# A change to a kernel

A Trainium2 kernel in raw Bass. Each change is traced through the code before it is run; then its result is given, and at the end why.

## The inputs

From the reference program:

~~~python
kernel_name = 'mk_decoder_postln_d1_seqx_r8_82f4a5'
~~~

The reference program's inputs, by name, type and shape:

~~~text
x: float32 [16, 64, 512]
ctx_4096: float32 [16, 64, 512]
pos_BxS2: int32 [16, 64]
mask_BxSxS2_ik0: int32 [16, 64, 64]
L0_attn_Wq: float32 [512, 512]
L0_attn_Wk: float32 [512, 128]
L0_attn_Wv: float32 [512, 128]
L0_attn_Wo: float32 [512, 512]
L0_xattn_Wq: float32 [512, 4096]
L0_xattn_Wk: float32 [512, 1024]
L0_xattn_Wv: float32 [512, 1024]
L0_xattn_Wo: float32 [4096, 512]
L0_ffn_weight: float32 [512, 512]
L0_ffn_bias: float32 [512]
L0_ffn_centroids: float32 [64, 512]
L0_ffn_assignments: int32 [512]
~~~

## The kernel

This version passes the check below. Parts that the changes do not touch are left out, as marked.

~~~python
from contextlib import ExitStack
import concourse.bass as bass
from concourse import mybir
F32 = mybir.dt.float32
F32R = mybir.dt.float32r
I32 = mybir.dt.int32
ALU = mybir.AluOpType
ACT = mybir.ActivationFunctionType
AX = mybir.AxisListType
P = 128
B, S, E = 16, 64, 512
T = B * S // P
EC = E // P
# ... lines 14 to 17 left out
H2, G2, D2 = 32, 8, 128
HG = H2 // G2
SCALE2 = 1.0 / D2 ** 0.5
NEG2 = -1e9 * D2 ** 0.5
UN = 4
U = G2 * UN
NC = 64
# ... lines 25 to 31 left out
def decoder_layer(nc, x, ctx_in, pos, mask, w1q, w1k, w1v, w1o, w2q, w2k, w2v, w2o,
                  fw, fbias, fcent, fassign, c_ident, c_causal, c_rope1, c_rope2, out):
    stack = ExitStack()
    with stack:
        def sb(name, n, dt=F32, p=P):
            return stack.enter_context(nc.sbuf_tensor(name, [p, n], dt))
        def sem(name):
            return stack.enter_context(nc.semaphore(name))
        arena_r = sb("arena_r", 8192 + 25088, F32R)
        arena_f = sb("arena_f", 5120 + 4096 + 1024 + 6784)
        ident = sb("ident", P)
# ... lines 43 to 47 left out
        class Carver:
            def __init__(self, arena, at):
                self.arena, self.at = arena, at
            def take(self, n):
                v = self.arena[:, self.at:self.at + n]
                self.at += n
                return v
        def parts(carver, n):
            return [carver.take(n), carver.take(n)]
        def cut(ap, **kw):
            names = list(kw)
            return ap.rearrange(f"p ({' '.join(names)}) -> p {' '.join(names)}", **kw)
# ... lines 60 to 63 left out
        raw = f.take(5120)
        res = cut(f.take(T * E), t=T, n=E)
        cs = cut(f.take(T * P), t=T, n=P)
        f1, f2, f3 = (Carver(arena_f, f.at) for _ in range(3))
# ... lines 68 to 77 left out
        x_st = f1.take(E)
        t1q, t2q = f1.take(E), f1.take(E)
        t1k, t2k = f1.take(KV1), f1.take(KV1)
        v_raw = f1.take(KV1)
        v_st = cut(f1.take(2 * G1 * D1), b=2, j=4, x=2 * D1)
        sc1 = [f1.take(512), f1.take(512)]
        p1 = [f1.take(512) for _ in range(4)]
        x1n = f1.take(E)
        w1_raw = cut(raw[:, 0:EC * (E + 2 * KV1)], c=EC, n=E + 2 * KV1)
        w1out_raw = cut(raw[:, EC * (E + 2 * KV1):5120], c=HG, n=E)
        r3.at = r2.at
        w2q_s = [cut(v, c=EC, j=2, f=2, n=P) for v in parts(r2, EC * HG * D2)]
        w2kv_s = [cut(v, c=EC, n=2 * D2) for v in parts(r2, EC * 2 * D2)]
        w2o_s = [cut(v, h=HG, n=E) for v in parts(r2, HG * E)]
        qT2 = [cut(v, j=2, b=4, h=2, q=S) for v in parts(r2, HG * 2 * P)]
        cT = [cut(v, c=EC, n=B * S) for v in parts(r2, EC * B * S)]
        kT2 = cut(r2.take(4 * P), i=2, n=2 * P)
        v2 = [[cut(v, i=2, n=D2) for v in parts(r2, 2 * D2)] for _ in range(2)]
        pT2 = [cut(v, i=2, n=2 * P) for v in parts(r2, 4 * P)]
        at2 = [cut(v, h=HG, n=2 * P) for v in parts(r2, HG * 2 * P)]
        u1q, u2q = (cut(f2.take(1024), f=2, j=2, n=2 * P) for _ in range(2))
# ... lines 99 to 107 stand in the diff
        fwT = [cut(v, c=EC, n=E) for v in parts(r3, EC * E)]
        fcT = [cut(v, c=EC, n=NC) for v in parts(r3, EC * NC)]
        masked = [f3.take(E), f3.take(E)]
        fw_raw = cut(raw[:, 0:2048], c=EC, n=E)
        fc_raw = raw[0:NC, 2048:2560]
        bias_b = raw[:, 2560:3072]
        onehot = raw[0:NC, 3072:3584]
        row_sel = raw[:, 3584:4096]
        dots_T = [m[0:NC, :] for m in masked]
        assign_f = raw[0:NC, 4096:4608]
        dots = raw[:, 4608:5120]
# ... lines 119 to 133 left out
        banks = [psum(f"bank{i}")[:] for i in range(4)]
        s_banks = psum("s_bank", 1024)[:]
# ... lines 136 to 141 stand in the diff
        d_ident, d_w1o, d_x, d_const, d_res = sem("d_ident"), sem("d_w1o"), sem("d_x"), sem("d_const"), sem("d_res")
        d_pos, d_cs = sem("d_pos"), sem("d_cs")
        d_mask, d_ctx, d_v = sem("d_mask"), [sem("d_ctx0"), sem("d_ctx1")], sem("d_v")
        d_w2q, d_w2kv, d_w2o = sem("d_w2q"), sem("d_w2kv"), sem("d_w2o")
        d_fw, d_fc, d_out = sem("d_fw"), sem("d_fc"), sem("d_out")
        s_w1h, s_w1l, s_init, s_dinit = sem("s_w1h"), sem("s_w1l"), sem("s_init"), sem("s_dinit")
        s_w1oh, s_w1ol = sem("s_w1oh"), sem("s_w1ol")
        s_gate = sem("s_gate")
        s_xT, s_xh, s_xl = sem("s_xT"), sem("s_xh"), sem("s_xl")
        s_q, s_kv = sem("s_q"), sem("s_kv")
        s_rq, s_rk, s_qs, s_ks = sem("s_rq"), sem("s_rk"), sem("s_qs"), sem("s_ks")
        s_qh, s_ql, s_kh, s_kl = sem("s_qh"), sem("s_ql"), sem("s_kh"), sem("s_kl")
        s_vr, s_vh, s_vl = sem("s_vr"), sem("s_vh"), sem("s_vl")
        s_qk, s_qke = sem("s_qk"), sem("s_qke")
        s_s, s_cp, s_mx, s_sub = sem("s_s"), sem("s_cp"), sem("s_mx"), sem("s_sub")
        s_ex, s_sum, s_rc, s_pn = sem("s_ex"), sem("s_sum"), sem("s_rc"), sem("s_pn")
        s_pt, s_ph, s_pl = sem("s_pt"), sem("s_ph"), sem("s_pl")
        s_pv, s_ah, s_al, s_wo = sem("s_pv"), sem("s_ah"), sem("s_al"), sem("s_wo")
# ... lines 160 to 166 stand in the diff
        c_q, c_kv, c_rq, c_rk, c_qs, c_ks = (sem(n) for n in ("c_q", "c_kv", "c_rq", "c_rk", "c_qs", "c_ks"))
        c_vh, c_vl, c_kt, c_kh, c_kl, c_qh, c_ql = (
            sem(n) for n in ("c_vh", "c_vl", "c_kt", "c_kh", "c_kl", "c_qh", "c_ql"))
        c_s, c_cr, c_ad, c_cp, c_mx, c_sub, c_ex = (
            sem(n) for n in ("c_s", "c_cr", "c_ad", "c_cp", "c_mx", "c_sub", "c_ex"))
        c_sum, c_rc, c_pn, c_pt, c_ph, c_pl = (sem(n) for n in ("c_sum", "c_rc", "c_pn", "c_pt", "c_ph", "c_pl"))
        c_pv, c_ah, c_al, c_wo, c_acc = (sem(n) for n in ("c_pv", "c_ah", "c_al", "c_wo", "c_acc"))
        f_wT, f_wh, f_wl, f_st, f_var, f_pow, f_xn, f_hit = (
            sem(n) for n in ("f_wT", "f_wh", "f_wl", "f_st", "f_var", "f_pow", "f_xn", "f_hit"))
        f_sel, f_m, f_r, f_nm = sem("f_sel"), sem("f_m"), sem("f_r"), sem("f_nm")
        f_xT, f_xh, f_xl, f_dots, f_dense, f_dn = (
            sem(n) for n in ("f_xT", "f_xh", "f_xl", "f_dots", "f_dense", "f_dn"))
        f_half, f_halfc = sem("f_half"), sem("f_halfc")
        f_v, f_cnt, f_rs, f_ex, f_y, f_g = (sem(n) for n in ("f_v", "f_cnt", "f_rs", "f_ex", "f_y", "f_g"))
        PASSES = ((0, 0), (0, 1), (1, 0))
        def is_unit(u):
            return u < U if isinstance(u, int) else True
        def starts_with(u):
            return isinstance(u, int) and u == 0
        def turns_ctx(u):
            return isinstance(u, int) and u < UN
# ... lines 188 to 193 left out
        def f32(ap):
            return ap.bitcast(F32)
# ... lines 196 to 201 left out
        def _(sp):
# ... lines 203 to 208 left out
            sp.dma_start(ident[:], c_ident).then_inc(d_ident, 16)
            sp.dma_start(pos_i[:], pos).then_inc(d_pos, 16)
            for w, at in ((w1k, E), (w1v, E + KV1)):
                sp.dma_start(w1_raw[:, :, at:at + KV1], w.rearrange("(c p) n -> p c n", p=P)).then_inc(d_w1kv, 16)
            sp.dma_start(rope1[:], c_rope1).then_inc(d_const, 16)
            sp.dma_start(causal[:], c_causal).then_inc(d_const, 16)
            w1o_v = w1o.rearrange("(g h d) n -> g d h n", g=G1, h=HG)
# ... lines 216 to 222 left out
            def stage_v(t, first):
                sp.wait_ge(s_vr, t + 1)
                if not first:
# ... lines 226 to 229 left out
                                     v_raw[S * b:S * b + S].rearrange("p (j x) -> p j x", x=2 * D1)
                                     [:, :, D1 * h:D1 * h + D1]).then_inc(d_v, 16)
# ... lines 232 to 237 stand in the diff
            wq_v = w2q.rearrange("(c p) n -> p c n", p=P)
            wk_v = w2k.rearrange("(c p) n -> p c n", p=P)
            wv_v = w2v.rearrange("(c p) n -> p c n", p=P)
            def load_q(g):
                sp.dma_start(w2q_raw, wq_v[:, :, bass.ds(g * HG * D2, HG * D2)]).then_inc(d_w2q, 16)
# ... lines 243 to 245 left out
            def load_o(g):
                sp.dma_start(w2o_raw, w2o[bass.ds(g * HG * D2, HG * D2), :].rearrange("(h p) n -> p h n", p=P)
                             ).then_inc(d_w2o, 16)
# ... lines 249 to 271 stand in the diff
                    load_kv(g + 1)
                elif c == 1:
                    sp.wait_ge(c_wol, 4 * g + 4)
                    load_q(g + 1)
# ... lines 276 to 284 stand in the diff
            stage_v(T - 2, False)
# ... lines 286 to 296 stand in the diff
                for c in range(UN):
                    slot(UN * g + c, g, c)
            for u in range(U - UN, U - 2):
# ... lines 300 to 306 stand in the diff
            sp.wait_ge(c_cp, U - 2)
            sp.dma_start(assign_i, fassign.rearrange("(o n) -> o n", o=1).broadcast_to([NC, E])).then_inc(d_fc, 16)
# ... lines 309 to 314 left out
        def _(pe):
            def product(bank, lhs, rhs, chunks):
                for c in range(chunks):
                    for n, (a, b) in enumerate(PASSES):
                        mm = pe.matmul(bank, lhs(a, c), rhs(b, c), start=(c == 0 and n == 0),
                                       stop=(c == chunks - 1 and n == 2))
                return mm
            TX, BQ, BKV, TR, SB, BO = banks[0], banks[1], banks[2], banks[3:5], banks[5:7], banks[7]
            def a_stage(t):
                pe.wait_ge(d_x, 16 * (t + 1))
                for c in range(EC):
                    mm = pe.transpose(BQ[:, c * P:(c + 1) * P], x_st[:, c * P:(c + 1) * P], ident[:])
                mm.then_inc(s_xT, 1)
            def b_stage(t, first):
                pe.wait_ge(s_xl, t + 1)
                for c in range(EC):
                    if first:
                        pe.wait_ge(s_w1l, c + 1)
                    for n, (a, b) in enumerate(PASSES):
                        mm = pe.matmul(BQ[:], xt[a][:, c, :], w1[b][:, c, 0:E], start=(c == 0 and n == 0),
                                       stop=(c == EC - 1 and n == 2))
                mm.then_inc(s_q, 1)
            def kv_stage(t, first):
                if first:
                    pe.wait_ge(s_w1l, EC + 1)
# ... lines 340 to 345 stand in the diff
                    pe.wait_ge(s_pl, 4 * v + u - 1)
                pe.wait_ge(s_pn, 4 * v + u + 1)
                for i in range(4):
                    mm = pe.transpose(TR[u % 2][:, i * P:(i + 1) * P], p1[u][:, i * P:(i + 1) * P], ident[:])
                mm.then_inc(s_pt, 1)
            def pv_stage(v, half_, first):
                if half_ == 0:
                    pe.wait_ge(s_vl, v + 1)
                    if not first:
                        pe.wait_ge(s_al, v)
                pe.wait_ge(s_pl, 4 * v + 2 * half_ + 2)
                for j in range(2 * half_, 2 * half_ + 2):
                    for n, (a, k) in enumerate(PASSES):
                        for b in range(2):
                            mm = pe.matmul(BO[:, 2 * P * b:2 * P * (b + 1)], vpad[a][:, b, j * P:(j + 1) * P],
# ... lines 361 to 363 left out
                if half_ == 1:
                    mm.then_inc(s_pv, 1)
            QK = (TX, TR[0], TR[1])
            def qk_stage(t, first):
# ... lines 368 to 370 left out
                for j, (kind, n) in enumerate((("q", 0), ("q", 1), ("k", 0), ("q", 2), ("q", 3), ("k", 1))):
                    if j == 2:
                        pe.wait_ge(s_kl, t + 1)
                    if j >= 3:
                        pe.wait_ge(s_qke, 6 * t + j - 2)
                    elif j > 0 and not first:
                        pe.wait_ge(s_pl, 4 * t - 2 + j)
                    for i in range(4):
                        m = 4 * n + i
                        src = f32(stack_q[:, 2 * m:2 * m + 2, :].rearrange("p h r -> p (h r)")) \
                            if kind == "q" else f32(stack_k[:, m, :])
                        mm = pe.transpose(QK[j % 3][:, i * P:(i + 1) * P], src, ident[:])
                    mm.then_inc(s_qk, 1)
            def wo_stage(v, t, first):
                pe.wait_ge(s_al, v + 1)
                if first:
                    pe.wait_ge(s_w1ol, HG)
                if t is None:
                    pe.wait_ge(s_res, v)
                else:
                    pe.wait_ge(s_qke, 6 * t + 4)
                product(TX[:], lambda a, c: at1[a][:, c, :, :].rearrange("p b q -> p (b q)"),
                        lambda b, c: w1out[b][:, 2 * (c % 2) + c // 2, :], 4).then_inc(s_wo, 1)
            def s_stage(t, units, first):
                even, odd = units
                pe.wait_ge(s_qke, 6 * t + 3 + 3 * (even // 2))
                if even >= 2 or not first:
                    pe.wait_ge(s_cp, 4 * t + odd - 1)
                for i in range(4):
                    g = 4 * (even // 2) + i
                    for b in range(2):
                        for u in units:
                            rows = slice(S * (u % 2), S * (u % 2) + S)
                            mm = pe.matmul(SB[u % 2][:, (4 * b + i) * S:(4 * b + i + 1) * S],
                                           qT1[rows, b, 2 * g:2 * g + 2, :].rearrange("p j q -> p (j q)"),
                                           kT1[rows, g, b * S:(b + 1) * S], start=True, stop=True)
                            if i == 3 and b == 1:
                                mm.then_inc(s_s, 1)
            def x1_stage(w, i, bank=BKV):
# ... lines 410 to 413 left out
                for c in range(EC):
                    mm = pe.transpose(bank[:, c * P:(c + 1) * P], x1n[:, c * P:(c + 1) * P], ident[:])
# ... lines 416 to 424 stand in the diff
                start = not old
                b_stage(i, start)
                if old:
                    pt_stage(v, 0)
                    pt_stage(v, 1)
                if old:
                    pe.wait_ge(s_cp, 4 * i)
                kv_stage(i, start)
# ... lines 433 to 445 stand in the diff
                    pv_stage(v, 0, not oldest)
# ... lines 447 to 452 stand in the diff
            BQ2, BKV2, TR2, BS2, BO2 = banks[0:2], banks[2], banks[3], banks[4:6], banks[6:8]
            def q_proj(c, j, f):
# ... lines 455 to 472 left out
            def ctx_turn(t):
                pe.wait_ge(d_ctx[t % 2], 16 * (t // 2) + 16)
# ... lines 475 to 509 stand in the diff
                                       start=(h == 0 and n == 0), stop=(h == HG - 1 and n == 2))
                mm.then_inc(c_wo, 1)
            def scores(u, first):
# ... lines 513 to 519 stand in the diff
                        high, low_ = (w[:, h, b].rearrange("p h q -> p (h q)") for w in qT2)
                        pe.matmul(BS2[h][:, at:at + 2 * S], high, kT2[:, :, b * S:(b + 1) * S],
                                  start=True, stop=False, skip_group_check=True)
                        mm = pe.matmul(BS2[h][:, at + S:at + 2 * S], low_, kT2[:, 0, b * S:(b + 1) * S],
                                       start=False, stop=True, skip_group_check=True)
                mm.then_inc(c_s, 1)
            def slot(u, g, c):
                c1, g1 = (c + 1) % UN, g + (c + 1) // UN
                c2, g2 = (c + 2) % UN, g + (c + 2) // UN
                q_next, kv_next = is_unit(u + 2), is_unit(u + 1)
                first = starts_with(u)
                if turns_ctx(u + 1):
                    pe.wait_ge(c_rk, u + 1)
                    pe.wait_ge(c_vl, u + 1)
                    ctx_turn(2 * c1)
                    pe.wait_ge(c_kl, u + 1)
                    ctx_turn(2 * c1 + 1)
                if not first:
                    out_proj(u - 1, 1)
                if q_next:
                    pe.wait_ge(c_wql, 4 * g2 + 4)
                    q_pair(u + 2, c2, 0)
                if kv_next:
                    pe.wait_ge(c_wkl, 2 * g1 + 2)
                    kv_pair(u + 1, c1)
                p_turn(u)
                if q_next:
                    pe.wait_ge(c_rq, 2 * u + 4)
                    q_proj(c2, 1, 0)
                pv(u, c, first)
                if q_next:
                    q_proj(c2, 1, 1).then_inc(c_q, 1)
                if kv_next:
                    k_turn(u + 1, False)
                pe.wait_ge(c_wol, 4 * g + 4)
                out_proj(u, 0)
                if kv_next:
                    scores(u + 1, False)
# ... lines 558 to 611 left out
            WT = (banks[0], banks[1], banks[2], banks[4])
            pe.wait_ge(d_fw, 16)
            pe.wait_ge(c_rq, 2 * U)
            pe.wait_ge(c_rk, U)
            pe.wait_ge(c_vl, U)
            for c in range(EC):
                if c == 3:
                    pe.wait_ge(c_ad, U)
                for j in range(EC):
                    mm = pe.transpose(WT[c][:, j * P:(j + 1) * P], fw_raw[:, j, c * P:(c + 1) * P], ident[:])
                mm.then_inc(f_wT, 1)
            pe.wait_ge(d_fc, 16 * 3)
            pe.wait_ge(f_wl, 1)
            for c in range(EC):
                mm = pe.transpose(banks[0][:, c * NC:(c + 1) * NC], fc_raw[:, c * P:(c + 1) * P], ident[0:NC, 0:NC])
            mm.then_inc(f_wT, 1)
            p_turn(v)
            def x3_turn(t):
                pe.wait_ge(f_xn, t + 1)
                if t < 2:
                    pe.wait_ge(f_wl, t + 2)
                else:
                    pe.wait_ge(f_xl, t - 1)
                for c in range(EC):
                    mm = pe.transpose(banks[1 + t % 2][:, c * P:(c + 1) * P], res[:, t, c * P:(c + 1) * P], ident[:])
                mm.then_inc(f_xT, 1)
            def cluster_dots(half):
                pe.wait_ge(f_wl, EC + 1)
# ... lines 640 to 642 left out
            def dots_turn(half):
                pe.wait_ge(f_halfc, half + 1)
                for t in range(4 * half, 4 * half + 4):
                    mm = pe.transpose(banks[5][:, t * NC:(t + 1) * NC], dots_T[half][:, (t % 4) * P:(t % 4 + 1) * P],
                                      ident[0:NC, 0:NC])
                mm.then_inc(f_dots, 1)
            DB = (banks[3], banks[4], banks[6], banks[7], banks[1], banks[2])
            def dense(t):
                if t >= len(DB):
                    pe.wait_ge(f_dn, t - len(DB) + 1)
                product(DB[t % len(DB)][:], lambda a, c: xT[a][:, c, t * P:(t + 1) * P],
# ... lines 654 to 659 stand in the diff
            x3_turn(2)
            out_proj(v, 1)
# ... lines 662 to 668 stand in the diff
            x3_turn(7)
            cluster_dots(0)
# ... lines 671 to 674 left out
            pe.wait_ge(c_acc, 2 * U)
# ... lines 676 to 684 left out
        def _(act):
            def copy(dst, src, done):
                act.activation(dst, src, ACT.Copy).then_inc(done, 1)
            def x_high(t):
                act.wait_ge(s_xT, t + 1)
                copy(xt[0], banks[1][:].rearrange("p (c n) -> p c n", c=EC), s_xh)
# ... lines 691 to 693 left out
            for c in range(EC):
                act.wait_ge(d_w1q[c], 16)
                copy(w1[0][:, c, 0:E], w1_raw[:, c, 0:E], s_w1h)
            act.wait_ge(d_w1kv, 32)
            copy(w1[0][:, :, E:], w1_raw[:, :, E:], s_w1h)
# ... lines 699 to 710 stand in the diff
                    act.wait_ge(s_pv, v)
                copy(pT1[0][:, :, 2 * (u // 2):2 * (u // 2) + 2, u % 2, :],
                     banks[3 + u % 2][:].rearrange("p (b j n) -> p b j n", b=2, j=2), s_ph)
            def at_high(v, first):
                act.wait_ge(s_pv, v + 1)
                if not first:
                    act.wait_ge(s_wo, v)
                copy(at1[0], banks[7][:].rearrange("p (b a q) -> p a b q", b=2, a=4), s_ah)
            def expo(v, u):
                act.wait_ge(s_sub, 4 * v + u + 1)
                act.activation(p1[u], p1[u], ACT.Exp, scale=SCALE1).then_inc(s_ex, 1)
            def tile_steps(i):
                following, old, oldest = tile_stages(i)
                v, w = i - 1, i - 2
                if old:
# ... lines 726 to 728 left out
                if old:
                    act.wait_ge(s_qk, 6 * i)
                copy(stack_q.rearrange("p h (a b d) -> p h a b d", a=2, b=2)[:, :, 0],
# ... lines 732 to 747 left out
                if old:
                    act.wait_ge(s_s, 4 * i)
                for j, kind in enumerate("qqkqqk"):
                    act.wait_ge(s_qk, 6 * i + j + 1)
                    if j == 3 and following:
                        x_high(i + 1)
                    src = banks[(0, 3, 4)[j % 3]][:].rearrange("p (g n) -> p g n", g=4)
                    if kind == "q":
                        copy(qT1[:, :, 4 * n_q:4 * n_q + 4, :].rearrange("p b j q -> p j b q"),
                             src.rearrange("p g (b q) -> p g b q", b=2), s_qke)
                        n_q += 1
                    else:
                        copy(kT1[:, 4 * n_k:4 * n_k + 4, :], src, s_qke)
# ... lines 761 to 763 left out
                    wq_high(0, 3)
# ... lines 765 to 770 stand in the diff
                    act.wait_ge(s_pv, i)
                copy(v_blocks(vpad[0]), v_st, s_vh)
                if oldest:
                    act.wait_ge(s_x1n, w + 1)
                    copy(res[:, bass.ds(w, 1), :].rearrange("p t n -> p (t n)"), x1n, s_x1c)
# ... lines 776 to 781 left out
            def x1_high(w, bank=banks[2]):
                act.wait_ge(s_x1T, w + 1)
                copy(xT[0][:, :, bass.ds(w * P, P)], bank[:].rearrange("p (c n) -> p c n", c=EC), s_x1h)
            def wq_high(g, h):
                act.wait_ge(d_w2q, 16 * (g + 1))
                copy(head_of(w2q_s[0], h), raw_head(h), c_wqh)
            def wkv_high(g, i):
                act.wait_ge(d_w2kv, 32 * (g + 1))
                copy(w2kv_s[0][:, 2 * i:2 * i + 2, :], w2kv_raw[:, 2 * i:2 * i + 2, :], c_wkh)
            def wo_high(g, h):
                act.wait_ge(d_w2o, 16 * (g + 1))
                copy(w2o_s[0][:, h, :], w2o_raw[:, h, :], c_woh)
            def ctx_high(t):
                act.wait_ge(c_xT, t + 1)
# ... lines 796 to 819 stand in the diff
            def exponents(u):
                act.wait_ge(c_sub, u + 1)
                act.activation(p2, p2, ACT.Exp, scale=SCALE2).then_inc(c_ex, 1)
            def slot(u, g, c):
                c1 = (c + 1) % UN
# ... lines 825 to 837 stand in the diff
                    else:
# ... lines 839 to 850 stand in the diff
                        wq_high(g + 1, h)
# ... lines 852 to 858 stand in the diff
            tile_steps(1)
# ... lines 860 to 868 left out
            q_high(0, 0)
            q_high(0, 1)
            act.wait_ge(s_x1n, v)
            copy(res[:, v - 1, :], x1n, s_x1c)
            v_high(0, 0)
            x1_high(v - 1, banks[7])
            k_high(0)
            act.wait_ge(s_x1n, T)
            copy(res[:, v, :], x1n, s_x1c)
            x1_high(v, banks[7])
            for u in range(UN):
                slot(u, 0, u)
            with act.Fori(1, G2 - 1) as g:
                for c in range(UN):
                    slot(UN * g + c, g, c)
            for u in range(U - UN, U - 1):
                slot(u, G2 - 1, u % UN)
            v = U - 1
            corrections(v)
            exponents(v)
            def fw_high(c):
                act.wait_ge(f_wT, c + 1)
                copy(fwT[0][:, c, :], banks[(0, 1, 2, 4)[c]][:], f_wh)
            def x3_high(t):
                act.wait_ge(f_xT, t + 1)
                copy(xT[0][:, :, t * P:(t + 1) * P], banks[1 + t % 2][:].rearrange("p (c n) -> p c n", c=EC), f_xh)
            def dots_copy(half):
                act.wait_ge(f_half, half + 1)
# ... lines 897 to 907 stand in the diff
            dots_copy(1)
# ... lines 909 to 915 left out
        def _(pool):
# ... lines 917 to 925 left out
            def gather_rope(t):
                pool.indirect_dma_start(cs[:, t, :], None, c_rope2,
# ... lines 928 to 944 left out
            def tile_steps(i):
                following, old, oldest = tile_stages(i)
# ... lines 947 to 989 left out
            def wo_low(g, h):
                pool.wait_ge(c_woh, 4 * g + h + 1)
                pool.tensor_tensor(w2o_s[1][:, h, :], w2o_raw[:, h, :], f32(w2o_s[0][:, h, :]),
                                   ALU.subtract).then_inc(c_wol, 1)
# ... lines 994 to 1000 stand in the diff
                pool.wait_ge(c_rc, u + 1)
                pool.tensor_tensor(cut(p2, b=8, k=S), cut(p2, b=8, k=S), bcast(sm2, 2, S),
                                   ALU.mult).then_inc(c_pn, 1)
            def slot(u, g, c):
                split = not (isinstance(g, int) and g == G2 - 1)
                shift(u)
                normalise(u)
                if c == 0:
                    wo_low(g, 0)
                if is_unit(u + 2):
                    sum_q(u + 2, 0)
                if c == 0:
                    wo_low(g, 1)
                if is_unit(u + 1):
                    sum_k(u + 1)
                if split and c == 1:
                    wq_low(g + 1, 0)
                if is_unit(u + 2):
                    sum_q(u + 2, 1)
                if split and c == 1:
                    wq_low(g + 1, 1)
                if split and c == 2:
                    wkv_low(g + 1, 0)
                    wkv_low(g + 1, 1)
# ... lines 1025 to 1069 left out
        def _(dve):
            def low(dst, src, high, done):
                dve.tensor_tensor(dst, src, f32(high), ALU.subtract).then_inc(done, 1)
# ... lines 1073 to 1140 left out
            def total(v, u):
                dve.wait_ge(s_ex, 4 * v + u + 1)
# ... lines 1143 to 1145 left out
            def tile_steps(i):
                following, old, oldest = tile_stages(i)
# ... lines 1148 to 1198 left out
            def ctx_low(t):
                dve.wait_ge(c_xh, t + 1)
                low(cT[1][:, :, t * P:(t + 1) * P], ctx_bank(t)[:].rearrange("p (c n) -> p c n", c=EC),
                    cT[0][:, :, t * P:(t + 1) * P], c_xl)
            def rope2_q(u, c, j):
                dve.wait_ge(c_q, 2 * u + j + 1)
                if not starts_with(u):
                    dve.wait_ge(d_qs, 64 * u)
                q = banks[j][:].rearrange("p (f n) -> p f n", f=2)
                tok = slice(2 * c * P, 2 * c * P + 2 * P)
                dve.tensor_tensor(u1q[:, :, j, :], q, bcast(cosT[:, tok], 1, 2), ALU.mult)
                dve.tensor_tensor(u2q[:, :, j, :], q, bcast(sinT[:, tok], 1, 2), ALU.mult).then_inc(c_rq, 1)
            def rope2_k(u, c, first):
                dve.wait_ge(c_kv, u + 1)
                if not first:
# ... lines 1214 to 1216 left out
                cos = bcast(cs[:, 2 * c:2 * c + 2, 0:64], 2, 2)
                sin = cs[:, 2 * c:2 * c + 2, 64:128]
                dve.tensor_tensor(t1, k, cos, ALU.mult)
                dve.scalar_tensor_tensor(t2[:, :, 0, :], k[:, :, 1, :], -1.0, sin, ALU.mult, ALU.mult)
# ... lines 1221 to 1227 stand in the diff
            def add_out(v, c, i):
                dve.wait_ge(c_wo, 2 * v + i + 1)
                y = res[:, 2 * c + i, :]
                dve.tensor_tensor(y, banks[6 + i][:], y, ALU.add).then_inc(c_acc, 1)
            def accumulate(v, c, i):
                add_out(v, c, i)
                if isinstance(v, int) and v >= U - UN:
                    dve.wait_ge(c_acc, 2 * v + i + 1)
                    stats(2 * c + i, 2 * c + i)
# ... lines 1237 to 1250 left out
            def masked_max2(u, c):
# ... lines 1252 to 1255 left out
                dve.tensor_tensor(cut(sc2, x=8, k=S), s_pairs[:, :, 0, :], cut(corr2, x=8, k=S), ALU.add).then_inc(c_ad, 1)
                dve.wait_ge(c_ad, u + 1)
# ... lines 1258 to 1262 left out
            def total2(v):
                dve.wait_ge(c_ex, v + 1)
# ... lines 1265 to 1277 stand in the diff
            def wq_low(g, h):
                dve.wait_ge(c_wqh, 4 * g + h + 1)
                low(head_of(w2q_s[1], h), raw_head(h), head_of(w2q_s[0], h), c_wql)
            def slot(u, g, c):
                c1, c2 = (c + 1) % UN, (c + 2) % UN
# ... lines 1283 to 1313 stand in the diff
                accumulate(u, c, 0)
            def values_low(u, c):
                dve.wait_ge(c_vh, u + 1)
                low(v2[c % 2][1], banks[2][:].rearrange("p (i n) -> p i n", i=2)[:, :, D2:2 * D2], v2[c % 2][0], c_vl)
# ... lines 1318 to 1326 left out
            p_low(v, 0)
            total(v, 3)
# ... lines 1329 to 1335 stand in the diff
            rope2_q(0, 0, 1)
            stats1(v - 1)
# ... lines 1338 to 1342 left out
            q2_low(0, 0)
            q2_low(0, 1)
# ... lines 1345 to 1348 left out
            values_low(0, 0)
# ... lines 1350 to 1363 left out
            for u in range(U - UN, U - 1):
                slot(u, G2 - 1, u % UN)
# ... lines 1366 to 1369 left out
            def fw_low(c):
                dve.wait_ge(f_wh, c + 1)
                low(fwT[1][:, c, :], banks[(0, 1, 2, 4)[c]][:], fwT[0][:, c, :], f_wl)
            def x3_low(t):
                dve.wait_ge(f_xh, t + 1)
                at = slice(t * P, (t + 1) * P)
                low(xT[1][:, :, at], banks[1 + t % 2][:].rearrange("p (c n) -> p c n", c=EC), xT[0][:, :, at], f_xl)
            v, c = U - 1, UN - 1
# ... lines 1378 to 1381 left out
            total2(v)
            fw_low(0)
# ... lines 1384 to 1395 stand in the diff
            x3_low(0)
            x3_low(1)
            norm_tile(4)
            norm_tile(5)
            accumulate(v, c, 0)
            x3_low(2)
            norm_tile(6)
            accumulate(v, c, 1)
# ... lines 1404 to 1412 left out
            dve.wait_ge(c_wol, 4 * G2)
# ... lines 1414 to 1502 left out
~~~

## The check

Each version is built for the chip and then run in the instruction-level simulator with its race detector on. The run must end, and the outputs must be finite and agree with the reference within bounds. A version can fail by a data race, a semaphore race, a deadlock, NaN or inf, wrong values, a read of memory that it has not written, or a refusal by the build. The simulator fills memory that was never written with NaN and refuses most reads of bytes that still belong to an earlier tile. The race detector takes semaphore waits and drains, with what follows from them, as order. Queue order serves between TensorE's matmuls and transposes, except in the row-tile case below; on another engine it does not order a compute instruction's write after an earlier compute instruction's read, whatever the distance. It also counts as data races, when nothing orders them, two engines on one PSUM bank and 32-partition quadrant, reads included; two matmuls from different row tiles of one tiling mode into one bank and quadrant; and two Pool instructions in which different Q7 cores both read or both write the same 16 partitions, the cores being counted from each operand's start partition. A wait on an engine's compute instruction covers its earlier compute instructions. Most reads of SBUF or PSUM bytes last written under another tensor's name are refused, padding included.

## Change 1, to the kernel above

~~~diff
--- before.py
+++ after.py
@@ -99,9 +99,12 @@
         u1k, u2k = f2.take(256), f2.take(256)
         p2 = f2.take(512)
         sc2, corr2 = f2.take(512), f2.take(512)
+        q_st = cut(f2.take(HG * 2 * P), j=2, b=4, h=2, q=S)
+        assert f2.at <= 17024
         f2.at = f1.at
         ctx_st = [f2.take(E), f2.take(E)]
         cosT, sinT = raw[:, 0:B * S], raw[:, B * S:2 * B * S]
+        turned = raw[:, 2048:3072]
         w2kv_raw = cut(raw[:, 2048:3072], c=EC, n=256)
         w2q_raw = cut(raw[:, 3072:5120], c=EC, n=512)
         w2o_raw = cut(raw[:, 3072:5120], h=HG, n=E)
@@ -136,6 +139,7 @@
         banks += [s_banks[:, 0:512], s_banks[:, 512:1024]]
         banks += [psum(f"bank{i}")[:] for i in (6, 7)]
         s_pairs = cut(s_banks, x=8, i=2, k=S)
+        second_half = cut(s_banks, s=2, h=2 * HG, q=S)[:, :, 0:HG, :]
         cluster_hit = sb("cluster_hit", P, F32)
         ones = sb("ones", P)
         d_w1q, d_w1kv = [sem(f"d_w1q{c}") for c in range(EC)], sem("d_w1kv")
@@ -160,7 +164,7 @@
         s_res, s_ln, s_lp, s_x1n = sem("s_res"), sem("s_ln"), sem("s_lp"), sem("s_x1n")
         s_x1c, s_x1T, s_x1h, s_x1l = sem("s_x1c"), sem("s_x1T"), sem("s_x1h"), sem("s_x1l")
         r_neg, r_turn, r_table = sem("r_neg"), sem("r_turn"), sem("r_table")
-        d_qs = sem("d_qs")
+        d_qs, d_table = sem("d_qs"), sem("d_table")
         c_xT, c_xh, c_xl = sem("c_xT"), sem("c_xh"), sem("c_xl")
         c_wqh, c_wql, c_wkh, c_wkl = sem("c_wqh"), sem("c_wql"), sem("c_wkh"), sem("c_wkl")
         c_woh, c_wol = sem("c_woh"), sem("c_wol")
@@ -232,6 +236,10 @@
             sp.wait_ge(s_dinit, 5)
             stage_v(0, True)
             next_x(2)
+            sp.wait_ge(r_table, 2)
+            for table, half_ in ((cosT, 0), (sinT, S)):
+                for h in range(2):
+                    sp.dma_start(table[S * h:S * h + S, :], turned[half_:half_ + S, :]).then_inc(d_table, 16)
             with sp.Fori(1, T - 2) as t:
                 stage_v(t, False)
                 next_x(t + 2)
@@ -249,23 +257,23 @@
             def load_ctx(t):
                 sp.dma_start(ctx_st[t % 2], ctx_in[t * P:(t + 1) * P, :]).then_inc(d_ctx[t % 2], 16)
             def stage_q(u):
+                if not starts_with(u):
+                    sp.wait_ge(c_ql, 2 * u)
                 sp.wait_ge(c_qs, 4 * u + 4)
-                if not starts_with(u):
-                    sp.wait_ge(c_s, u)
                 for f in range(2):
                     for h in range(2):
-                        sp.dma_start(f32(qT2[1][S * f:S * f + S, :, :, h, :].rearrange("p j b q -> p (j b) q")),
+                        sp.dma_start(q_st[S * f:S * f + S, :, :, h, :].rearrange("p j b q -> p (j b) q"),
                                      u1q[S * h:S * h + S, f].rearrange("p j (b q) -> p (j b) q", b=4)
                                      ).then_inc(d_qs, 16)
             def slot(u, g, c):
                 last = isinstance(g, int) and g == G2 - 1
-                if is_unit(u + 1):
-                    stage_q(u + 1)
                 if turns_ctx(u + 2):
                     for t in (2 * c + 4, 2 * c + 5):
                         sp.wait_ge(c_xT, t - 1)
                         load_ctx(t)
                 if last:
+                    if is_unit(u + 2):
+                        stage_q(u + 2)
                     return
                 if c == 0:
                     sp.wait_ge(c_wkl, 2 * g + 2)
@@ -276,9 +284,11 @@
                 elif c == 2:
                     sp.wait_ge(c_wql, 4 * g + 8)
                     load_o(g + 1)
+                stage_q(u + 2)
             sp.wait_ge(s_w1l, EC + 1)
             sp.wait_ge(s_w1ol, HG)
             load_q(0)
+            sp.wait_ge(d_table, 64)
             load_kv(0)
             load_ctx(0)
             load_ctx(1)
@@ -286,11 +296,12 @@
             stage_v(T - 1, False)
             sp.wait_ge(c_wql, 4)
             load_o(0)
-            sp.wait_ge(s_qk, 6 * T)
+            sp.wait_ge(s_ex, 4 * T)
             stage_q(0)
             for t in (2, 3):
                 sp.wait_ge(c_xT, t - 1)
                 load_ctx(t)
+            stage_q(1)
             for u in range(UN):
                 slot(u, 0, u)
             with sp.Fori(1, G2 - 1) as g:
@@ -300,7 +311,6 @@
                 slot(u, G2 - 1, u % UN)
             sp.wait_ge(c_rq, 2 * U)
             sp.dma_start(fw_raw, fw.rearrange("(c p) n -> p c n", p=P)).then_inc(d_fw, 16)
-            slot(U - 2, G2 - 1, UN - 2)
             sp.wait_ge(c_wkl, 2 * G2)
             sp.dma_start(fc_raw, fcent).then_inc(d_fc, 16)
             sp.dma_start(bias_b, fbias.rearrange("(o n) -> o n", o=1).broadcast_to([P, E])).then_inc(d_fc, 16)
@@ -340,6 +350,8 @@
                 product(BKV[:, 0:2 * KV1], lambda a, c: xt[a][:, c, :],
                         lambda b, c: w1[b][:, c, E:E + 2 * KV1], EC).then_inc(s_kv, 1)
             def pt_stage(v, u):
+                if isinstance(v, int) and v == 0 and u < 2:
+                    pe.wait_ge(r_table, u + 1)
                 if u < 2:
                     pe.wait_ge(s_qke, 6 * v + 5 + u)
                 else:
@@ -416,9 +428,11 @@
                 mm.then_inc(s_x1T, 1)
             def table_turn():
                 pe.wait_ge(d_cs, 16 * T)
-                for t in range(T):
-                    mm = pe.transpose(s_banks[:, t * P:(t + 1) * P], cs[:, t, :], ident[:])
-                mm.then_inc(r_turn, 1)
+                pe.wait_ge(s_qke, 6)
+                for n in range(2):
+                    for t in range(4):
+                        mm = pe.transpose(banks[3 + n][:, t * P:(t + 1) * P], cs[:, 4 * n + t, :], ident[:])
+                    mm.then_inc(r_turn, 1)
             def tile_steps(i):
                 following, old, oldest = tile_stages(i)
                 v, w = i - 1, i - 2
@@ -433,13 +447,9 @@
                 if old:
                     pt_stage(v, 2)
                     pt_stage(v, 3)
-                if isinstance(i, int) and i == 0:
-                    table_turn()
                 if following:
                     pe.wait_ge(s_rq, i + 1)
                     a_stage(i + 1)
-                if isinstance(i, int) and i == 0:
-                    pe.wait_ge(r_table, 4)
                 qk_stage(i, start)
                 s_stage(i, (0, 1), start)
                 if old:
@@ -447,6 +457,8 @@
                     pv_stage(v, 1, not oldest)
                 if oldest:
                     x1_stage(w, i)
+                if start:
+                    table_turn()
                 s_stage(i, (2, 3), start)
                 if old:
                     wo_stage(v, i, not oldest)
@@ -475,35 +487,37 @@
                 for c in range(EC):
                     mm = pe.transpose(ctx_bank(t)[:, c * P:(c + 1) * P], ctx_st[t % 2][:, c * P:(c + 1) * P], ident[:])
                 mm.then_inc(c_xT, 1)
+            PB2 = (banks[3], banks[5])
             def p_turn(u):
                 pe.wait_ge(c_pn, u + 1)
                 pe.wait_ge(c_kl, u + 1)
                 for i in range(2):
                     for h in range(2):
-                        mm = pe.transpose(TR2[:, (2 * i + h) * P:(2 * i + h + 1) * P],
+                        mm = pe.transpose(PB2[i][:, h * P:(h + 1) * P],
                                           p2[:, (2 * h + i) * P:(2 * h + i + 1) * P], ident[:])
-                mm.then_inc(c_pt, 1)
+                    mm.then_inc(c_pt, 1)
             def pv(u, c, first):
-                pe.wait_ge(c_pl, u + 1)
                 pe.wait_ge(c_vl, u + 1)
                 if not first:
                     pe.wait_ge(c_acc, 2 * u)
                 for i in range(2):
+                    bank = (BO2, BS2)[i]
+                    pe.wait_ge(c_pl, 2 * u + i + 1)
                     for n, (a, b) in enumerate(PASSES):
                         for s in range(2):
                             rows = slice(S * s, S * s + S)
-                            mm = pe.matmul(BO2[s][:, 256 * i:256 * i + 256], v2[c % 2][a][rows, i, :],
+                            mm = pe.matmul(bank[s][:, 0:256], v2[c % 2][a][rows, i, :],
                                            pT2[b][rows, i, :], start=(n == 0), stop=(n == 2))
-                mm.then_inc(c_pv, 1)
+                    mm.then_inc(c_pv, 1)
             def k_turn(u, first):
                 pe.wait_ge(c_ks, u + 1)
                 if not first:
-                    pe.wait_ge(c_pl, u)
+                    pe.wait_ge(c_pl, 2 * u)
                 for i in range(2):
                     mm = pe.transpose(TR2[:, i * P:(i + 1) * P], u1k[:, i * P:(i + 1) * P], ident[:])
                 mm.then_inc(c_kt, 1)
             def out_proj(u, i):
-                pe.wait_ge(c_al, 2 * u + 2)
+                pe.wait_ge(c_al, 3 * u + i + 2)
                 for h in range(HG):
                     for n, (a, b) in enumerate(PASSES):
                         mm = pe.matmul(BO2[i][:], at2[a][:, h, i * P:(i + 1) * P], w2o_s[b][:, h, :],
@@ -513,7 +527,7 @@
                 pe.wait_ge(c_ql, 2 * u + 2)
                 pe.wait_ge(c_kl, u + 1)
                 if not first:
-                    pe.wait_ge(c_ad, u)
+                    pe.wait_ge(c_al, 3 * u)
                 for h in range(2):
                     for b in range(4):
                         at = 2 * b * S
@@ -654,6 +668,7 @@
                         lambda b, c: fwT[b][:, c, :], EC).then_inc(f_dense, 1)
             x3_turn(0)
             x3_turn(1)
+            pe.wait_ge(f_wl, EC)
             pv(v, v % UN, False)
             pe.wait_ge(c_wol, 4 * G2)
             out_proj(v, 0)
@@ -662,7 +677,7 @@
             x3_turn(3)
             x3_turn(4)
             pe.wait_ge(f_wl, EC + 1)
-            pe.wait_ge(c_pl, U)
+            pe.wait_ge(c_pl, 2 * U)
             dense(0)
             x3_turn(5)
             x3_turn(6)
@@ -699,12 +714,9 @@
             act.wait_ge(d_w1o, 16 * G1)
             for h in range(HG):
                 copy(w1out[0][:, h, :], w1out_raw[:, h, :], s_w1oh)
-            def table_copy():
-                act.wait_ge(s_w1l, EC + 1)
-                act.wait_ge(r_turn, 1)
-                for table, src in ((cosT, s_banks[0:S, :]), (sinT, s_banks[S:P, :])):
-                    for h in range(2):
-                        copy(table[S * h:S * h + S, :], src, r_table)
+            def table_copy(n):
+                act.wait_ge(r_turn, n + 1)
+                copy(turned[:, 512 * n:512 * n + 512], banks[3 + n][:], r_table)
             def p_high(v, u, first):
                 act.wait_ge(s_pt, 4 * v + u + 1)
                 if u == 0 and not first:
@@ -765,6 +777,9 @@
                 if old:
                     at_high(v, not oldest)
                 expo(i, 0)
+                if not old:
+                    table_copy(0)
+                    table_copy(1)
                 expo(i, 1)
                 act.wait_ge(d_v, 64 * (i + 1))
                 if old:
@@ -796,24 +811,30 @@
                 copy(cT[0][:, :, t * P:(t + 1) * P], ctx_bank(t)[:].rearrange("p (c n) -> p c n", c=EC), c_xh)
             def q_high(u, j):
                 act.wait_ge(d_qs, 64 * u + 64)
-                copy(qT2[0][:, j], f32(qT2[1][:, j]), c_qh)
+                if starts_with(u):
+                    act.wait_ge(s_qk, 6 * T)
+                else:
+                    act.wait_ge(c_s, u)
+                copy(qT2[0][:, j], q_st[:, j], c_qh)
             def k_high(u):
                 act.wait_ge(c_kt, u + 1)
                 copy(kT2[:, 0, :], banks[3][:, 0:2 * P], c_kh)
             def v_high(u, c):
                 act.wait_ge(c_rk, u + 1)
                 copy(v2[c % 2][0], banks[2][:].rearrange("p (i n) -> p i n", i=2)[:, :, D2:2 * D2], c_vh)
-            def p2_high(u, first):
-                act.wait_ge(c_pt, u + 1)
-                if not first:
-                    act.wait_ge(c_pv, u)
-                copy(pT2[0], banks[3][:].rearrange("p (i n) -> p i n", i=2), c_ph)
-            def at2_high(u, s):
-                act.wait_ge(c_pv, u + 1)
+            def p2_high(u, i):
+                act.wait_ge(c_pt, 2 * u + i + 1)
+                if not starts_with(u):
+                    act.wait_ge(c_pv, 2 * u)
+                copy(pT2[0][:, i, :], banks[3 + 2 * i][:, 0:2 * P], c_ph)
+            def at2_high(u):
+                act.wait_ge(c_pv, 2 * u + 1)
                 if not starts_with(u):
                     act.wait_ge(c_wo, 2 * u)
-                copy(at2[0].rearrange("p h (i s q) -> p s i h q", i=2, s=2)[:, s],
-                     banks[6 + s][:].rearrange("p (i h q) -> p i h q", i=2, h=HG), c_ah)
+                for s in range(2):
+                    copy(at2[0][:, :, S * s:S * s + S], cut(banks[6 + s][:, 0:2 * P], h=HG, q=S), c_ah)
+                act.wait_ge(c_pv, 2 * u + 2)
+                copy(at2[0][:, :, P:2 * P].rearrange("p h (s q) -> p s h q", s=2), second_half, c_ah)
             def corrections(u):
                 act.wait_ge(c_s, u + 1)
                 copy(cut(corr2, x=8, k=S), s_pairs[:, :, 1, :], c_cr)
@@ -825,13 +846,13 @@
                 kv_next = is_unit(u + 1)
                 split = not (isinstance(g, int) and g == G2 - 1)
                 corrections(u)
+                if kv_next:
+                    q_high(u + 1, 0)
+                    q_high(u + 1, 1)
                 if turns_ctx(u + 1):
                     ctx_high(2 * c1)
                     ctx_high(2 * c1 + 1)
                 exponents(u)
-                if kv_next:
-                    q_high(u + 1, 0)
-                    q_high(u + 1, 1)
                 if c == 0:
                     if starts_with(u):
                         act.wait_ge(s_wo, T)
@@ -839,12 +860,12 @@
                         act.wait_ge(c_wo, 2 * u)
                     for h in range(HG):
                         wo_high(g, h)
-                p2_high(u, starts_with(u))
-                at2_high(u, 0)
-                at2_high(u, 1)
+                p2_high(u, 0)
+                p2_high(u, 1)
+                at2_high(u)
                 if kv_next:
+                    k_high(u + 1)
                     v_high(u + 1, c1)
-                    k_high(u + 1)
                 if split and c == 1:
                     act.wait_ge(c_q, 2 * u + 6)
                     for h in range(HG):
@@ -852,7 +873,6 @@
                 if split and c == 2:
                     wkv_high(g + 1, 0)
                     wkv_high(g + 1, 1)
-            table_copy()
             act.wait_ge(s_init, 3)
             tile_steps(0)
             act.wait_ge(d_res, 16)
@@ -897,11 +917,11 @@
                 copy(dots_T[half], banks[4 * half][0:NC, :], f_halfc)
             for c in range(EC):
                 fw_high(c)
-            p2_high(v, False)
+            p2_high(v, 0)
+            p2_high(v, 1)
             act.wait_ge(f_wT, EC + 1)
             copy(fcT[0], banks[0][:, 0:EC * NC].rearrange("p (c n) -> p c n", c=EC), f_wh)
-            at2_high(v, 0)
-            at2_high(v, 1)
+            at2_high(v)
             for t in range(T):
                 x3_high(t)
             dots_copy(0)
@@ -994,7 +1014,7 @@
             def shift(u):
                 pool.wait_ge(c_mx, u + 1)
                 if not starts_with(u):
-                    pool.wait_ge(c_pt, u)
+                    pool.wait_ge(c_pt, 2 * u)
                 pool.tensor_tensor(cut(p2, b=8, k=S), cut(sc2, b=8, k=S), bcast(mx2, 2, S),
                                    ALU.subtract).then_inc(c_sub, 1)
             def normalise(u):
@@ -1221,7 +1241,7 @@
                 dve.tensor_tensor(t2[:, :, 1, :], k[:, :, 0, :], sin, ALU.mult).then_inc(c_rk, 1)
             def q2_low(u, j):
                 dve.wait_ge(c_qh, 2 * u + j + 1)
-                low(qT2[1][:, j], f32(qT2[1][:, j]), qT2[0][:, j], c_ql)
+                low(qT2[1][:, j], q_st[:, j], qT2[0][:, j], c_ql)
             def k2_low(u):
                 dve.wait_ge(c_kh, u + 1)
                 low(kT2[:, 1, :], banks[3][:, 0:2 * P], kT2[:, 0, :], c_kl)
@@ -1265,13 +1285,18 @@
                 dve.tensor_reduce(sm2, cut(p2, b=8, k=S), AX.X, ALU.add).then_inc(c_sum, 1)
                 dve.wait_ge(c_sum, v + 1)
                 dve.reciprocal(sm2, sm2).then_inc(c_rc, 1)
-            def p2_low(v):
-                dve.wait_ge(c_ph, v + 1)
-                low(pT2[1], banks[3][:].rearrange("p (i n) -> p i n", i=2), pT2[0], c_pl)
-            def at2_low(u, s):
-                dve.wait_ge(c_ah, 2 * u + s + 1)
-                at = [w.rearrange("p h (i s q) -> p s i h q", i=2, s=2)[:, s] for w in at2]
-                low(at[1], banks[6 + s][:].rearrange("p (i h q) -> p i h q", i=2, h=HG), at[0], c_al)
+            def p2_low(u, i):
+                dve.wait_ge(c_ph, 2 * u + i + 1)
+                low(pT2[1][:, i, :], banks[3 + 2 * i][:, 0:2 * P], pT2[0][:, i, :], c_pl)
+            def at2_low(u):
+                for s in range(2):
+                    dve.wait_ge(c_ah, 3 * u + s + 1)
+                    low(at2[1][:, :, S * s:S * s + S], cut(banks[6 + s][:, 0:2 * P], h=HG, q=S),
+                        at2[0][:, :, S * s:S * s + S], c_al)
+            def at2_low_second(u):
+                dve.wait_ge(c_ah, 3 * u + 3)
+                at = [w[:, :, P:2 * P].rearrange("p h (s q) -> p s h q", s=2) for w in at2]
+                low(at[1], second_half, at[0], c_al)
             def wo_low(g, h):
                 dve.wait_ge(c_woh, 4 * g + h + 1)
                 low(w2o_s[1][:, h, :], w2o_raw[:, h, :], w2o_s[0][:, h, :], c_wol)
@@ -1283,31 +1308,33 @@
                 q_next, kv_next = is_unit(u + 2), is_unit(u + 1)
                 split = not (isinstance(g, int) and g == G2 - 1)
                 masked_max2(u, c)
+                if not starts_with(u):
+                    accumulate(u - 1, (c - 1) % UN, 1)
+                if kv_next:
+                    q2_low(u + 1, 0)
                 if turns_ctx(u + 1):
                     ctx_low(2 * c1)
                     ctx_low(2 * c1 + 1)
-                if not starts_with(u):
-                    accumulate(u - 1, (c - 1) % UN, 1)
                 total2(u)
                 if kv_next:
-                    q2_low(u + 1, 0)
                     q2_low(u + 1, 1)
                 if q_next:
                     rope2_q(u + 2, c2, 0)
                 if c == 0:
                     wo_low(g, 2)
-                    wo_low(g, 3)
                 if kv_next:
                     rope2_k(u + 1, c1, False)
-                p2_low(u)
-                at2_low(u, 0)
-                at2_low(u, 1)
-                if kv_next:
-                    values_low(u + 1, c1)
+                p2_low(u, 0)
+                p2_low(u, 1)
+                if c == 0:
+                    wo_low(g, 3)
+                at2_low(u)
+                at2_low_second(u)
                 if q_next:
                     rope2_q(u + 2, c2, 1)
                 if kv_next:
                     k2_low(u + 1)
+                    values_low(u + 1, c1)
                 if split and c == 1:
                     wq_low(g + 1, 2)
                     wq_low(g + 1, 3)
@@ -1329,7 +1356,7 @@
             p_low(v, 1)
             dve.wait_ge(s_kl, T)
             dve.wait_ge(s_vl, T)
-            dve.wait_ge(r_table, 4)
+            dve.wait_ge(d_table, 64)
             rope2_q(0, 0, 0)
             p_low(v, 2)
             p_low(v, 3)
@@ -1384,12 +1411,13 @@
             fw_low(1)
             fw_low(2)
             norm_tile(2)
-            p2_low(v)
+            p2_low(v, 0)
+            p2_low(v, 1)
             fw_low(3)
             dve.wait_ge(c_acc, 2 * v)
             stats(2 * c - 1, 2 * c - 1)
-            at2_low(v, 0)
-            at2_low(v, 1)
+            at2_low(v)
+            at2_low_second(v)
             norm_tile(3)
             dve.wait_ge(f_wh, EC + 1)
             low(fcT[1], banks[0][:, 0:EC * NC].rearrange("p (c n) -> p c n", c=EC), fcT[0], f_wl)
~~~

### Trace

1. Inventory, in diff order.
- SBUF: adds `q_st` (1024 columns of f2) and `turned` = raw[2048:3072].
- PSUM view: adds `second_half`, columns 0:256 of banks 4 and 5.
- Semaphore: adds `d_table`.
- SP: four table DMAs after `r_table` 2. `stage_q` writes `q_st` after `c_ql` 2u and runs for u+2 at slot end. `load_kv(0)` waits `d_table` 64. The first `stage_q` waits `s_ex` 4T. The extra tail slot goes.
- PE: `table_turn` moves to banks 3 and 4 after the first scores, and `pt_stage` gains `r_table` waits. `p_turn` uses banks 3 and 5. `pv` half 0 uses banks 6/7, half 1 banks 4/5. `c_pt`, `c_pv`, `c_pl` count two per unit, `c_al` three. The tail waits `f_wl` EC.
- ACT: `table_copy(n)`, `q_high` from `q_st`, halves in `p2_high`, three copies in `at2_high`, `k_high` before `v_high`.
- Pool: `shift` waits `c_pt` 2u.
- DVE: matching lows, reordered slot, `wo_low(g, 3)` later, `values_low` after `k2_low`, `d_table` wait.

2. Space and overlay of `q_st`. f2 starts at 5120+4096+1024 = 10240. The takes 2048, 512, 512 and 1024 reach 14336, so `q_st` is 14336:15360. The raw cuts force KV1 = 128. f1 is then 512+1024+256+128+256+1024+2048+512 = 5760, ending at 16000. `ctx_st` is 16000:17024, exactly the arena's end, and does not meet `q_st`. `x1n` is 15488:16000, also clear. `q_st` does overlap p1[1], p1[2] and p1[3], 13952:15488.

3. Is p1 still in use when `stage_q(0)` writes? `s_ex` 4T only says that the exponentials are done; normalising and the transposes come later. The DMA also waits `c_qs` 4, the Pool's sums of unit 0, which need both rope products. On DVE the order is `p_low(v, 2)`, `p_low(v, 3)`, then `rope2_q(0, 0, 1)`. `p_low(v, 3)` follows `s_ph`, hence `s_pt` 4T, hence the last read of p1. The body of `sum_q` is left out, but its input is that rope product. The overlay closes through `c_qs`, not through `s_ex`.

4. Reuse of `q_st`. `stage_q(1)` waits `c_ql` 2 and `c_qs` 8; a middle `stage_q(17)` waits 34 and 72; `stage_q(31)` waits 62 and 128. Each `c_ql` value means both DVE lows of the preceding unit are done, and they follow the ACT reads by `c_qh`. `d_qs` gains 64 per unit. The next unit's DMAs start only after the ACT read, so its wait 64u+64 cannot be met by other increments. The DVE wait 64u for the rope of unit u also precedes `c_qs` of that unit.

5. Overwrite of qT2. `q_high(u)` waits `c_s` u, so scores(u-1) is done; for unit 0 it waits `s_qk` 6T. The low writes qT2[1] after `c_qh`. The old DMA guard therefore moved to ACT intact. The operands are fp32 sources and an f32r destination.

6. Does SP deadlock with staging at slot end? Slot 0 waits `c_xT` 3 and 4 (PE slot 0), `c_wkl` 2, then `c_ql` 4 and `c_qs` 12 for unit 2. These come from DVE and Pool slot 0, `c_qs` 12 after `q_proj(c2, 1, 1)` of PE slot 0. Slot 1 waits `c_wol` 4, given in DVE slot 0. Slot 2 waits `c_wql` 8, given in slot 1. `q_high(u + 1)` in ACT slot u needs the stage of SP slot u-1, so no cycle. The tail's slots 28 and 29 stage units 30 and 31, which is all of them.

7. Tables. PE passes `s_w1l` EC+1 in `kv_stage(0)`, before `table_turn`; `r_turn` carries that to ACT, so the removed ACT wait is covered before raw[2048:3072] is overwritten. The turn waits `s_qke` 6, so banks 3 and 4 are evacuated. `pt_stage(0, 0)` and `(0, 1)` wait `r_table` 1 and 2 before reusing them. Between `expo(0, 0)` and `expo(0, 1)`, ACT waits only for PE work whose inputs are earlier. The DMAs send rows 0:64 (cos) and 64:128 (sin) to both halves of each table. `d_table` 64 guards `load_kv(0)` and the first `rope2_q`.

8. Probability transposes, unit 0, 17 and 31. `p_turn(u)` writes bank 5 after `c_pn` u+1, which follows the maxima, so ACT's and DVE's score reads are over. `c_pt` becomes 2, 36, 64. `p2_high(u, i)` waits 2u+i+1 and reads bank 3, then 5. The low follows each by `c_ph`. ACT on bank 5 beside DVE on bank 3 is not a collision. `c_pv` 2u protects pT2, and `c_pt` 2u protects p2 from `shift`.

9. `pv`. Half 0 waits `c_pl` 2u+1 and `c_acc` 2u, then writes banks 6 and 7. Half 1 waits `c_pl` 2u+2, so both reads of bank 5 have ended, then writes 4 and 5. Row tile s always goes to its own bank, so the row tiles do not meet. Each chain starts with its own `start` in a bank with no other open group.

10. Evacuation counts. ACT gives `c_ah` 3u+1, 3u+2 after `c_pv` 2u+1, and 3u+3 after 2u+2. DVE follows with `c_al` 3u+1 to 3u+3. `out_proj(u, 0)` needs columns 0:128 and waits 3u+2; `out_proj(u, 1)` waits 3u+3. `scores(u + 1)` waits 3u+3, so banks 4 and 5 are free; the DVE order makes that cover the old `c_ad` too. The shapes [128,4,64] and [128,2,4,64] match. Each DVE low has one PSUM input.

11. Does the reorder of `values_low` free bank 2 too early? `ctx_turn` and `pv` wait `c_vl` explicitly. The body of `kv_pair` is left out; whether it waits `c_vl` in slots without a context turn cannot be read. A guard that leaned on `c_kl` covering the value low would now be too weak. No printed line shows such a guard, and this remains an unseen point.

12. DVE and ACT slot order. `accumulate(u - 1, ..., 1)` now precedes `ctx_low`; PE issues that projection without needing `ctx_low`. `kv_pair` then can wait for the context. `p_turn` on bank 3 follows `total2` and `exponents`, which follow both context reads. `wo_low(g, 3)` after `p2_low` still precedes `at2_low`, and `out_proj` waits `c_wol` for it.

13. Tail. The fw transpose in bank 4 is read by `fw_low(3)`; `pe.wait_ge(f_wl, EC)` precedes `pv(v)`, which now writes bank 4. DVE reaches `fw_low(3)` after `p2_low(v, 1)`, which needs only `p_turn(v)`, issued earlier. `dense(0)` on bank 3 waits `c_pl` 64, and `dense` on bank 4 comes after `out_proj(v, 1)` and its `c_al` 96. No cycle appears.

14. Weighing. No printed line yields a fault. The riskiest new access is the DMA into `q_st` over p1, closed by `sp.wait_ge(c_qs, 4 * u + 4)` behind `p_low(v, 3)`. The residual doubt is a hidden guard of bank 2, which would show as a data race. The forecast is a pass.

Verdict before the run: it passes the check (chance of passing: 77 in 100).

### Result

The version passed the check. It also gave the right result on a Trainium2 chip.

## Why change 1 passed

A near version failed with a data race:

~~~text
PsumBankConflict: PSUM bank conflict (core 0): DVE READ(bank3) and the earlier Activation READ(bank3) both use PSUM bank 3, partitions 0-31, and nothing orders them: the earlier instruction is Activation instruction #215 and engine DVE is only synchronized with Activation instructions through #214.
Prior Instruction I-3590 : ACT Activation wait:S[c_pt]>=1 out=[dt.float32r@arena_r_set+30464:[[33280, 128], [1, 256]]] in=[dt.float32@bank3_set+256:[[512, 128], [1, 256]], 0, 1, 0] func=ActivationFunctionType.Copy  update:S[c_ph]++1
[cut]
~~~

From that version to this one (the hunks that bear on the fault; 8 others are left out):

~~~diff
--- before.py
+++ after.py
@@ -487,4 +488,5 @@
                     mm = pe.transpose(ctx_bank(t)[:, c * P:(c + 1) * P], ctx_st[t % 2][:, c * P:(c + 1) * P], ident[:])
                 mm.then_inc(c_xT, 1)
+            PB2 = (banks[3], banks[5])
             def p_turn(u):
                 pe.wait_ge(c_pn, u + 1)
@@ -492,7 +494,7 @@
                 for i in range(2):
                     for h in range(2):
-                        mm = pe.transpose(TR2[:, (2 * i + h) * P:(2 * i + h + 1) * P],
+                        mm = pe.transpose(PB2[i][:, h * P:(h + 1) * P],
                                           p2[:, (2 * h + i) * P:(2 * h + i + 1) * P], ident[:])
-                mm.then_inc(c_pt, 1)
+                    mm.then_inc(c_pt, 1)
             def pv(u, c, first):
                 pe.wait_ge(c_vl, u + 1)
@@ -500,11 +502,12 @@
                     pe.wait_ge(c_acc, 2 * u)
                 for i in range(2):
+                    bank = (BO2, BS2)[i]
                     pe.wait_ge(c_pl, 2 * u + i + 1)
                     for n, (a, b) in enumerate(PASSES):
                         for s in range(2):
                             rows = slice(S * s, S * s + S)
-                            mm = pe.matmul(BO2[s][:, 256 * i:256 * i + 256], v2[c % 2][a][rows, i, :],
+                            mm = pe.matmul(bank[s][:, 0:256], v2[c % 2][a][rows, i, :],
                                            pT2[b][rows, i, :], start=(n == 0), stop=(n == 2))
-                mm.then_inc(c_pv, 1)
+                    mm.then_inc(c_pv, 1)
             def k_turn(u, first):
                 pe.wait_ge(c_ks, u + 1)
@@ -525,5 +528,5 @@
                 pe.wait_ge(c_kl, u + 1)
                 if not first:
-                    pe.wait_ge(c_ad, u)
+                    pe.wait_ge(c_al, 3 * u)
                 for h in range(2):
                     for b in range(4):
@@ -820,14 +824,16 @@
                 copy(v2[c % 2][0], banks[2][:].rearrange("p (i n) -> p i n", i=2)[:, :, D2:2 * D2], c_vh)
             def p2_high(u, i):
-                act.wait_ge(c_pt, u + 1)
+                act.wait_ge(c_pt, 2 * u + i + 1)
                 if not starts_with(u):
-                    act.wait_ge(c_pv, u)
-                copy(pT2[0][:, i, :], banks[3][:, 2 * P * i:2 * P * i + 2 * P], c_ph)
-            def at2_high(u, i, s):
-                act.wait_ge(c_pv, u + 1)
+                    act.wait_ge(c_pv, 2 * u)
+                copy(pT2[0][:, i, :], banks[3 + 2 * i][:, 0:2 * P], c_ph)
+            def at2_high(u):
+                act.wait_ge(c_pv, 2 * u + 1)
                 if not starts_with(u):
                     act.wait_ge(c_wo, 2 * u)
-                copy(at2[0][:, :, P * i + S * s:P * i + S * s + S],
-                     banks[6 + s][:, 2 * P * i:2 * P * i + 2 * P].rearrange("p (h q) -> p h q", h=HG), c_ah)
+                for s in range(2):
+                    copy(at2[0][:, :, S * s:S * s + S], cut(banks[6 + s][:, 0:2 * P], h=HG, q=S), c_ah)
+                act.wait_ge(c_pv, 2 * u + 2)
+                copy(at2[0][:, :, P:2 * P].rearrange("p h (s q) -> p s h q", s=2), second_half, c_ah)
             def corrections(u):
                 act.wait_ge(c_s, u + 1)
@@ -1286,9 +1288,14 @@
             def p2_low(u, i):
                 dve.wait_ge(c_ph, 2 * u + i + 1)
-                low(pT2[1][:, i, :], banks[3][:, 2 * P * i:2 * P * i + 2 * P], pT2[0][:, i, :], c_pl)
-            def at2_low(u, i, s):
-                dve.wait_ge(c_ah, 4 * u + 2 * i + s + 1)
-                at = [w[:, :, P * i + S * s:P * i + S * s + S] for w in at2]
-                low(at[1], banks[6 + s][:, 2 * P * i:2 * P * i + 2 * P].rearrange("p (h q) -> p h q", h=HG), at[0], c_al)
+                low(pT2[1][:, i, :], banks[3 + 2 * i][:, 0:2 * P], pT2[0][:, i, :], c_pl)
+            def at2_low(u):
+                for s in range(2):
+                    dve.wait_ge(c_ah, 3 * u + s + 1)
+                    low(at2[1][:, :, S * s:S * s + S], cut(banks[6 + s][:, 0:2 * P], h=HG, q=S),
+                        at2[0][:, :, S * s:S * s + S], c_al)
+            def at2_low_second(u):
+                dve.wait_ge(c_ah, 3 * u + 3)
+                at = [w[:, :, P:2 * P].rearrange("p h (s q) -> p s h q", s=2) for w in at2]
+                low(at[1], second_half, at[0], c_al)
             def wo_low(g, h):
                 dve.wait_ge(c_woh, 4 * g + h + 1)
~~~

The tightest spot is the overlap between ACT's and DVE's split of the probabilities. DVE starts on half 0 as soon as `c_ph` reaches 2u+1, while ACT goes straight on to half 1. In the near version both halves lay in bank 3, at columns `2 * P * i`. The message shows ACT's copy from `bank3_set+256`, waiting `c_pt` 1. DVE also read bank 3 but was synchronized only through the Activation instruction before it. The DVE side is likely `p2_low(0, 0)`, since its own id is cut.

The rule is the check's, and the skill page on PSUM agrees: two engines on one bank and quadrant collide even when both read and the columns differ.

Here `PB2 = (banks[3], banks[5])` puts half 1 in bank 5, and `banks[3 + 2 * i]` follows it on both readers. DVE on bank 3 then runs beside ACT on bank 5, and DVE's bank 5 read waits for `c_ph` 2u+2.

The output halves had the same shape in the near version: ACT's half 1 read of bank 6 beside DVE's half 0 read, a likely second race that no run shows. Now `pv` puts half 1 in banks 4 and 5 through `bank = (BO2, BS2)[i]`. `at2_low_second` waits for `c_ah` 3u+3, and `scores` waits `c_al` 3u, so the borrowed banks are empty before new scores.

The trace in hindsight. The forecast was right. Step 8 decided it, with steps 9 and 10 for the output banks; step 14 ranked the `q_st` overlay as riskiest instead, though the near run shows that the bank split was the tight place.

Step 6 is false in "`c_wol` 4, given in DVE slot 0": Pool's `wo_low(g, 0)` and `wo_low(g, 1)` give two of the four. Step 13 is false in "needs only `p_turn(v)`": `p2_high` for unit 31 also waits `c_pv` 62, from the earlier unit 30, so no cycle follows.

Steps 3, 11 and 12 rested on left-out code: `sum_q`, `kv_pair` and `ctx_bank`. The pass settles step 11's doubt about bank 2 for the check.

To carry over. When a PSUM evacuation by two engines is split into halves so that one engine starts while the other goes on, check that the halves lie in different banks, since different columns of one bank still conflict, reads included. Where the new bank is borrowed, check that its next writer waits for the last reader, as `scores` does on `c_al`.
